# A change to a kernel

A Trainium2 kernel in Tile. Each change is traced through the code before it is run; then its result is given, and at the end why.

## The inputs

From the reference program:

~~~python
kernel_name = 'mk_flamingo_gated_d2_seqx_r4_1784e0'
~~~

The reference program's inputs, by name, type and shape:

~~~text
x: float32 [4, 512, 512]
itok_BxS_13_99985: int32 [4, 512]
ctx_2048: float32 [4, 512, 512]
g_xattn: float32 [2]
g_ffn: float32 [2]
L0_ffn_w_gate: float32 [2048, 512]
L0_ffn_w_up: float32 [2048, 512]
L0_ffn_w_down: float32 [512, 2048]
L1_xattn_gamma: float32 []
L1_ffn_gate_w: float32 [512, 64]
L1_ffn_bias: float32 [64]
L1_ffn_w_gate: float32 [64, 512, 192]
L1_ffn_w_up: float32 [64, 512, 192]
L1_ffn_w_down: float32 [64, 192, 512]
L1_ffn_ws_gate: float32 [512, 192]
L1_ffn_ws_up: float32 [512, 192]
L1_ffn_ws_down: float32 [192, 512]
~~~

## The kernel

This version passes the check below. Parts that the changes do not touch are left out, as marked.

~~~python
from collections import deque
from contextlib import ExitStack
import concourse.bass as bass
import concourse.tile as tile
from concourse import mybir
from concourse._compat import with_exitstack
from concourse.masks import make_identity, make_upper_triangular
F32 = mybir.dt.float32
BF16 = mybir.dt.bfloat16
F8 = mybir.dt.float8e4
I32 = mybir.dt.int32
AF = mybir.ActivationFunctionType
ALU = mybir.AluOpType
AX = mybir.AxisListType
PSUM = bass.MemoryType.PSUM
DRAM = bass.MemoryType.DRAM
P = 128
B, S, D = 4, 512, 512
T = B * S
NT = T // P
KC = D // P
EPS = 1e-5
NE0 = 4
PER_EXPERT = 25000 // NE0
NS = NT + NE0 - 1
FI = 2048
BLK = 32
EXP_MASK = 0x7F800000
HD = S // 8
E, TOPK, F, GRP = 64, 6, 192, 8
FH = F // 2
KGRP = 4
ROUTE_SCALE = 2.5
CAP = 2 * (512 * TOPK // E)
TP = T + CAP
BIG = 3.0e38
# ... lines 37 to 58 left out
):
    nc = tc.nc
    PE, ACT, DVE, POOL = (getattr(mybir.EngineType, e) for e in ("PE", "Activation", "DVE", "Pool"))
    keep = ctx.enter_context(tc.tile_pool(name="keep", bufs=1))
    small = ctx.enter_context(tc.tile_pool(name="small", bufs=4))
    dram = ctx.enter_context(tc.tile_pool(name="dram", bufs=1, space=DRAM))
    x_rows = dram.tile([T + P, D], F32, name="x_rows")
    h_rows = dram.tile([TP, D + E], F32, name="h_rows")
    more_rows = dram.tile([TP, D], F32, name="more_rows")
    taken = dram.tile([1 + CAP * E + T * TOPK, 1], I32, name="taken")
    def iota(name, shape, pattern, base=0, channel=0, dtype=F32, pool=keep):
        t = pool.tile(shape, dtype, name=name)
        nc.gpsimd.iota(t, pattern=pattern, base=base, channel_multiplier=channel, allow_small_or_imprecise_dtypes=True)
        return t
    tid_i = keep.tile([NT, P], I32, name="tid_i")
    nc.sync.dma_start(tid_i, tok)
    gains = keep.tile([P, 5], F32, name="gains")
# ... lines 76 to 78 left out
    ident = keep.tile([P, P], F32, name="ident")
    make_identity(nc, ident)
    before = keep.tile([P, P], F32, name="before")
    make_upper_triangular(nc, before, val=1.0, diag=False)
    ones = keep.tile([P, P], F32, name="ones")
    nc.vector.memset(ones, 1.0)
    ident_bf = keep.tile([P, P], BF16, name="ident_bf")
# ... lines 86 to 90 left out
    def after(ins, others):
        for other in others:
            tc.add_manual_dep(
                ins.ins, other.ins.name, mybir.DependencyInfo(mybir.DependencyClass.Sync, mybir.DependencyReason.DATA),
                reason="what the table holds",
            )
    def put(table, to, what, by):
        ins = nc.gpsimd.indirect_dma_start(
            out=table[:, :], out_offset=bass.IndirectOffsetOnAxis(ap=to, axis=0), in_=what, in_offset=None
        )
        for other in by[1:]:
            tc.declare_no_dep(ins.ins, other.ins, reason="rows of their own")
        after(ins, by[:1])
        by.append(ins)
    def newton(a, scale=None, small=small):
        n = a.shape[1]
        y = small.tile([P, n], F32, name="ln_y", tag=f"ln_y{n}")
        nc.vector.tensor_scalar(y.bitcast(I32), a.bitcast(I32), 1, None, ALU.logical_shift_right)
        nc.vector.tensor_scalar(y.bitcast(I32), y.bitcast(I32), -1.0, float(0x5F3759DF), ALU.mult, ALU.add)
        t = small.tile([P, n], F32, name="ln_t", tag=f"ln_t{n}")
# ... lines 111 to 117 left out
    def row_sums(pool, rows, sums, i):
        for k, f in enumerate((AF.Identity, AF.Square)):
            waste = pool.tile([P, D], F32, name="waste", bufs=1)
            nc.scalar.activation(waste, rows, f, bias=rows[:, 0:1], scale=-1.0, accum_out=sums[:, k, i : i + 1])
    def row_factors(small, sums, tiles):
        n = len(tiles)
        mean = small.tile([P, 2, n], F32, name="ln_mean", tag=f"ln_mean{n}")
        nc.vector.tensor_scalar(mean, sums, 1.0 / D, None, ALU.mult)
        a = small.tile([P, n], F32, name="ln_a", tag=f"ln_a{n}")
        nc.vector.scalar_tensor_tensor(a, mean[:, 0, :], -1.0, mean[:, 0, :], ALU.mult, ALU.mult)
        nc.vector.scalar_tensor_tensor(a, a, EPS, mean[:, 1, :], ALU.add, ALU.add)
        y = newton(a, small=small)
        shift = small.tile([P, n], F32, name="ln_shift", tag=f"ln_shift{n}")
        for i, rows in enumerate(tiles):
            nc.vector.scalar_tensor_tensor(
                shift[:, i : i + 1], mean[:, 0, i : i + 1], rows[:, 0:1], y[:, i : i + 1], ALU.subtract, ALU.mult
            )
        return [(y[:, i : i + 1], shift[:, i : i + 1]) for i in range(n)]
    def normalized(dst, rows, stats):
        scale, shift = stats
        nc.scalar.activation(dst, rows, AF.Identity, bias=shift, scale=scale)
    context_pool = tc.tile_pool(name="c_pool", bufs=1)
    cT = context_pool.__enter__().tile([P, B * KC, S], F32, name="cT")
    mx_pool = tc.tile_pool(name="mx_pool", bufs=1)
    mxp = mx_pool.__enter__()
    wgT = mxp.tile([P, KC, FI], BF16, name="wgT")
    wuT = mxp.tile([P, KC, FI], BF16, name="wuT")
    wdT = mxp.tile([P, FI // P, D], BF16, name="wdT")
    with (
        tc.tile_pool(name="l0", bufs=2) as wp,
        tc.tile_pool(name="mxw", bufs=2) as qp,
        tc.tile_pool(name="l0_few", bufs=4) as few,
        tc.tile_pool(name="c_rows", bufs=2) as cp,
        tc.tile_pool(name="ps_t", bufs=4, space=PSUM) as ps_t,
        tc.tile_pool(name="ps_m", bufs=4, space=PSUM) as ps_m,
        tc.manual_schedule(engines={PE, ACT, DVE, POOL}),
    ):
        def rows_of(w, wT, rb):
            src = qp.tile([P, 2, D], F32, name="w_src", bufs=4)
            nc.sync.dma_start(src, w[bass.ts(rb, 2 * P), :].rearrange("(j p) d -> p j d", p=P))
            def turn(q):
                q = q.rearrange("p (j d) -> p j d", j=2)
                for k in range(0, KC, 2):
                    ps = ps_t.tile([P, 2, 2, P], BF16, name="w_ps", tag="t")
                    for i in range(2):
                        for j in range(2):
                            nc.tensor.transpose(ps[:, i, j, :], q[:, j, bass.ts(k + i, P)], ident_bf)
                    nc.scalar.copy(wT[:, k : k + 2, bass.ts(rb, 2 * P)], ps.rearrange("p i j q -> p i (j q)"))
            return src.rearrange("p j d -> p (j d)"), turn
        def half_row_of_down(ob, half):
            n = FI // 2
            src = qp.tile([P, n], F32, name="w_src", bufs=4)
            nc.sync.dma_start(src, w_down[bass.ts(ob, P), bass.ts(half, n)])
            def turn(q):
                for c in range(0, n // P, 4):
                    ps = ps_t.tile([P, 4, P], BF16, name="w_ps", tag="t")
                    for i in range(4):
                        nc.tensor.transpose(ps[:, i, :], q[:, bass.ts(c + i, P)], ident_bf)
                    at = half * (n // P) + c
                    nc.scalar.copy(wdT[:, at : at + 4, bass.ts(ob, P)], ps)
            return src, turn
        blocks = [(rows_of, (w, wT, rb)) for rb in range(FI // (2 * P)) for w, wT in ((w_gate, wgT), (w_up, wuT))]
        blocks += [(half_row_of_down, (ob, half)) for ob in range(KC) for half in range(2)]
        sources, rounded = deque(), deque()
        def fetch_weights(n):
            for _ in range(n):
                if left:
                    f, args = left.popleft()
                    sources.append(f(*args))
        def quantize():
            n = 2 * D
            nb = n // BLK
            magic = 1.5 * 2.0 ** (23 - 1)
            while sources:
                src, turn = sources.popleft()
                s3 = src.rearrange("p (k b) -> p k b", b=BLK)
                top = qp.tile([P, nb], F32, name="mx_top")
                nc.vector.tensor_reduce(top, s3, AX.X, ALU.max, apply_absolute_value=True)
                yield 1.21
                nc.vector.tensor_scalar(top.bitcast(I32), top.bitcast(I32), EXP_MASK, None, ALU.bitwise_and)
                inv = qp.tile([P, nb], F32, name="mx_inv")
                nc.vector.tensor_scalar(inv.bitcast(I32), top.bitcast(I32), -1.0, float(254 << 23), ALU.mult, ALU.add)
                wide = qp.tile([P, n], BF16, name="mx_wide")
                nc.scalar.copy(wide.rearrange("p (k b) -> p k b", b=BLK), top.unsqueeze(2).to_broadcast([P, nb, BLK]))
                yield 0.36
                nc.vector.tensor_tensor(s3, s3, inv.unsqueeze(2).to_broadcast([P, nb, BLK]), ALU.mult)
                yield 1.22
                e = qp.tile([P, n], F32, name="mx_e", bufs=1)
                nc.vector.tensor_scalar(e.bitcast(I32), src.bitcast(I32), EXP_MASK, None, ALU.bitwise_and)
                yield 0.69
                nc.vector.tensor_scalar(e, e, 0.25, None, ALU.max)
                yield 0.69
                nc.vector.scalar_tensor_tensor(src, e, magic, src, ALU.mult, ALU.add)
                yield 1.22
                q = qp.tile([P, n], BF16, name="w_q", bufs=3)
                nc.vector.scalar_tensor_tensor(q, e, -magic, src, ALU.mult, ALU.add)
                fetch_weights(1)
                yield 1.22
                nc.vector.tensor_scalar(q, q, 1.5, -1.5, ALU.min, ALU.max)
                yield 0.5
                nc.vector.tensor_mul(q, q, wide)
                rounded.append((turn, q))
                yield 0.69
        left = deque(blocks)
        weights = quantize()
        def some_weights(us):
            while us > 0:
                took = next(weights, None)
                if took is None:
                    return
                us -= took
        def turn_weights():
            if rounded:
                turn, q = rounded.popleft()
                turn(q)
        def turn_context(b):
            c_sb = c_rows.popleft()
            for k in range(KC):
                ps = ps_t.tile([P, D], F32, name="cT_ps", tag="t")
                for s in range(4):
                    nc.tensor.transpose(ps[:, bass.ts(s, P)], c_sb[:, s, bass.ts(k, P)], ident)
                nc.scalar.copy(cT[:, b * KC + k, :], ps)
        zeros = cp.tile([P, D + E], F32, name="zeros", bufs=1)
        nc.vector.memset(zeros, 0.0)
        with tc.tile_pool(name="route0", bufs=1) as rp:
            fetch_weights(1)
            c_rows = deque()
            for b in range(B):
                c_sb = cp.tile([P, 4, D], F32, name="c_sb")
                nc.sync.dma_start(c_sb, cx[bass.ts(b, S), :].rearrange("(j p) d -> p j d", p=P))
                c_rows.append(c_sb)
                if b == 1:
                    fetch_weights(3)
            nc.sync.dma_start(x_rows[:T, :], x[:, :])
            nc.sync.dma_start(x_rows[T:, :], zeros[:, :D])
            nc.sync.dma_start(h_rows[T:TP, :], zeros[:CAP, :])
            nc.sync.dma_start(out[T:TP, :], zeros[:CAP, :D])
            for j in range(NT):
                nc.sync.dma_start(more_rows[bass.ts(j, P), :], zeros[:, :D])
            nc.sync.dma_start(more_rows[T:TP, :], zeros[:CAP, :D])
            taken_by = [nc.sync.dma_start(taken[1 : CAP * E + 1, :].rearrange("(s e) o -> s (e o)", e=E), unused)]
            th = keep.tile([P, 4], F32, name="th")
# ... lines 260 to 267 left out
            eid = rp.tile([NT, P], F32, name="eid")
            hit = rp.tile([NT, P], F32, name="hit")
            tid = rp.tile([NT, P], F32, name="tid")
# ... lines 271 to 275 left out
            eT_ps = ps_t.tile([P, D], F32, name="eT_ps", tag="t")
            nc.tensor.transpose(eT_ps[:, :NT], eid, ident[:NT, :NT])
            hot = rp.tile([P, NT, NE0], F32, name="hot")
# ... lines 279 to 283 left out
            rank_ps = ps_m.tile([P, NT, NE0], F32, name="rank_ps", tag="m")
            nc.tensor.matmul(rank_ps.rearrange("p j e -> p (j e)"), before, hot2, start=True, stop=True)
            tot_ps = ps_m.tile([P, NT, NE0], F32, name="tot_ps", tag="m")
# ... lines 287 to 289 left out
            scan = [rp.tile([P, NT, NE0], F32, name=f"scan{i}") for i in range(2)]
# ... lines 291 to 298 left out
            need_i = rp.tile([P, NE0], I32, name="need_i")
            nc.vector.tensor_scalar(need_i, incl[:, NT - 1, :], float(P - 1), None, ALU.add)
            nc.vector.tensor_scalar(need_i, need_i, 7, None, ALU.logical_shift_right)
            need = rp.tile([P, NE0], F32, name="need")
            nc.vector.tensor_copy(need, need_i)
            first = rp.tile([P, NE0], F32, name="first")
# ... lines 305 to 307 left out
            pos = rp.tile([P, NT, NE0], F32, name="pos")
# ... lines 309 to 314 left out
            place = rp.tile([P, NT], I32, name="place")
            place_f = rp.tile([P, NT], F32, name="place_f")
            nc.vector.tensor_reduce(place_f, pos, AX.X, ALU.add)
            nc.vector.tensor_copy(place, place_f)
            row_i = rp.tile([P, NT], I32, name="row_i")
            nc.vector.tensor_scalar(row_i, place, P - 1, None, ALU.bitwise_and)
            tile_i = rp.tile([P, NT], I32, name="tile_i")
            nc.vector.tensor_scalar(tile_i, place, 7, None, ALU.logical_shift_right)
            hot_tile = rp.tile([P, 2, NT, NS], BF16, name="hot_tile")
# ... lines 324 to 329 left out
            hot_row = rp.tile([P, NT, P], BF16, name="hot_row")
# ... lines 331 to 337 left out
            at_ps = ps_m.tile([P, 2, NS], F32, name="at_ps", tag="m")
            for j in range(NT):
                nc.tensor.matmul(at_ps, hot_row[:, j, :], hot_tile[:, :, j, :], start=j == 0, stop=j == NT - 1)
            own = rp.tile([1, NS], F32, name="own")
            own1 = rp.tile([1, NS], F32, name="own1")
# ... lines 343 to 346 left out
            owner = keep.tile([1, NS], I32, name="owner")
            nc.vector.tensor_scalar(owner, own, float(KC), None, ALU.mult)
            at = rp.tile([P, 2, NS], F32, name="at")
            nc.vector.tensor_copy(at, at_ps)
            number = rp.tile([P, NS], F32, name="number")
            nc.vector.scalar_tensor_tensor(number, at[:, 1, :], float(P), at[:, 0, :], ALU.mult, ALU.add)
            pad = rp.tile([P, NS], F32, name="pad")
            nc.vector.scalar_tensor_tensor(pad, at[:, 1, :], 0.0, pad_no, ALU.is_equal, ALU.mult)
            to_row = keep.tile([P, NS], I32, name="to_row")
            nc.vector.scalar_tensor_tensor(to_row, number, float(-P), pad, ALU.add, ALU.add)
            from_row = keep.tile([P, NS], I32, name="from_row")
            nc.vector.tensor_scalar(from_row, to_row, float(T - 1), None, ALU.min)
        tg_x0, tg_x1, tg_f0, tg_f1 = (th[:, i : i + 1] for i in range(4))
        factors = keep.tile([P, 4], F32, name="factors")
# ... lines 361 to 365 left out
        stages = [{} for _ in range(NS)]
        XS = 11
        def take(i):
            xs = wp.tile([P, D], F32, name="xs", bufs=XS)
            nc.gpsimd.indirect_dma_start(
                out=xs[:, :],
                out_offset=None,
                in_=x[:, :],
                in_offset=bass.IndirectOffsetOnAxis(ap=from_row[:, i : i + 1], axis=0),
            )
            stages[i]["x"] = xs
        def normal(i):
            h = wp.tile([P, D], F32, name="h")
            normalized(h, stages[i].pop("x"), stages[i].pop("stats"))
            stages[i]["h"] = h
        def turned(i, what, name):
            a = stages[i].pop(what)
            ps = ps_t.tile([P, KC, P], F32, name="l0_ps", tag="t")
            for k in range(KC):
                nc.tensor.transpose(ps[:, k, :], a[:, bass.ts(k, P)], ident)
            aT = wp.tile([P, KC, P], F32, name=name)
            nc.scalar.copy(aT, ps)
            stages[i][name] = aT
        def times_context(i, what, name):
# ... lines 390 to 396 left out
            ps = ps_m.tile([P, D], F32, name="l0_mm", tag="m")
# ... lines 398 to 402 left out
        def squashed(i):
            s = wp.tile([P, D], F32, name="s")
            nc.scalar.activation(s, stages[i]["z"], AF.Silu)
            stages[i]["s"] = s
        def gated(i):
            s = stages[i]["s"]
            nc.vector.tensor_mul(s, s, stages[i].pop("z"))
        def add_rows(i):
            y_sb = wp.tile([P, D], F32, name="y_sb")
            nc.scalar.mul(y_sb, stages[i].pop("y"), tg_x0)
            nc.gpsimd.indirect_dma_start(
                out=x_rows[:, :],
                out_offset=bass.IndirectOffsetOnAxis(ap=to_row[:, i : i + 1], axis=0),
                in_=y_sb[:, :],
                in_offset=None,
                compute_op=ALU.add,
            )
        groups = [[0], [1, 2], [3, 4, 5, 6], [7, 8, 9, 10], [11, 12, 13, 14], [15, 16, 17, 18]]
        group_of = {i: g for g in groups for i in g}
        def sums_of(i):
            if i < NS:
                g = group_of[i]
                if i == g[0]:
                    stages[i]["sums"] = few.tile([P, 2, len(g)], F32, name="ln_sums", tag=f"ln_sums{len(g)}")
                row_sums(wp, stages[i]["x"], stages[g[0]]["sums"], i - g[0])
        def factors_from(i):
            if i < NS and group_of[i][0] == i:
                g = group_of[i]
                for j, s in zip(g, row_factors(few, stages[i].pop("sums"), [stages[j]["x"] for j in g])):
                    stages[j]["stats"] = s
# ... lines 433 to 447 left out
        for i in range(-2, NS):
            if i >= 0:
                turned(i, "s", "sT")
            if i + 2 < NS:
                turned(i + 2, "h", "hT")
            waiting = len(rounded)
            if waiting:
                turn_weights()
# ... lines 456 to 468 left out
            if i >= 0:
                add_rows(i)
                if i + XS < NS:
                    take(i + XS)
            sums_of(i + 7)
            some_weights(3.6)
            factors_from(i + 4)
        while rounded or sources:
            some_weights(8.0)
            turn_weights()
    with (
        tc.tile_pool(name="ffn", bufs=2) as fp,
        tc.tile_pool(name="ffn_few", bufs=4) as few,
        tc.tile_pool(name="ps_g", bufs=4, space=PSUM) as ps_g,
        tc.tile_pool(name="ps_a", bufs=2, space=PSUM) as ps_a,
        tc.tile_pool(name="ps_h", bufs=1, space=PSUM) as ps_h,
        tc.tile_pool(name="ps_y", bufs=1, space=PSUM) as ps_y,
        tc.manual_schedule(engines={PE, ACT, DVE, POOL}),
    ):
        stages = [{} for _ in range(NT)]
        def load(j):
            xt = fp.tile([P, D], F32, name="xt", bufs=9)
            nc.sync.dma_start(xt, x_rows[bass.ts(j, P), :])
            stages[j]["x"] = xt
        def block_scales(j, what, n):
            nb = n // BLK
            src = stages[j][what]
            s3 = src.rearrange("p (k b) -> p k b", b=BLK)
            top = fp.tile([P, nb], F32, name="mx_top", tag=f"mx_top{nb}")
            nc.vector.tensor_reduce(top, s3, AX.X, ALU.max, apply_absolute_value=True)
            nc.vector.tensor_scalar(top.bitcast(I32), top.bitcast(I32), EXP_MASK, None, ALU.bitwise_and)
            inv = fp.tile([P, nb], F32, name="mx_inv", tag=f"mx_inv{nb}")
            nc.vector.tensor_scalar(inv.bitcast(I32), top.bitcast(I32), -1.0, float(250 << 23), ALU.mult, ALU.add)
            wide = fp.tile([P, n], BF16, name="mx_wide", tag=f"mx_wide{n}")
            nc.scalar.copy(wide.rearrange("p (k b) -> p k b", b=BLK), top.unsqueeze(2).to_broadcast([P, nb, BLK]))
            stages[j]["mx", what] = inv, wide
        def block_round(j, what, n):
            nb = n // BLK
            src = stages[j].pop(what)
            inv, wide = stages[j].pop(("mx", what))
            q = fp.tile([P, n], F8, name="mx_q", tag=f"mx_q{n}", bufs=1)
            nc.vector.tensor_tensor(
                q.rearrange("p (k b) -> p k b", b=BLK), src.rearrange("p (k b) -> p k b", b=BLK),
                inv.unsqueeze(2).to_broadcast([P, nb, BLK]), ALU.mult, saturate=False,
            )
            most = 7.5 / 64.0
            c = fp.tile([P, n], BF16, name="mx_c", tag=f"mx_c{n}")
            nc.vector.tensor_scalar(c, q, most, -most, ALU.min, ALU.max)
            nc.vector.tensor_tensor(c, c, wide, ALU.mult)
            stages[j]["q", what] = c
        def normal(j):
            h = fp.tile([P, D], F32, name="h")
            normalized(h, stages[j].pop("x"), stages[j].pop("stats"))
            stages[j]["h"] = h
        def turned(j, what, n, pool, dst, at):
            q = stages[j].pop(("q", what))
            ps = pool.tile([P, n // P, P], BF16, name="q_ps", tag=f"q_ps{n}")
            for c in range(n // P):
                nc.tensor.transpose(ps[:, c, :], q[:, bass.ts(c, P)], ident_bf)
            nc.scalar.copy(dst[:, at : at + n // P, :], ps)
        def turned_rows(j):
            hT = fp.tile([P, KC, P], BF16, name="hT")
            turned(j, "h", D, ps_h, hT, 0)
            stages[j]["hT"] = hT
        def turned_hidden(j, half):
            if half == 0:
                stages[j]["iT"] = fp.tile([P, FI // P, P], BF16, name="iT")
            n = FI // 2
            turned(j, ("a", half), n, ps_a, stages[j]["iT"], half * (n // P))
        def gate_up(j, c):
            hT = stages[j]["hT"]
            got = []
            for wT in (wgT, wuT):
                ps = ps_g.tile([P, 512], F32, name="gu", tag="g")
                for k in range(KC):
                    nc.tensor.matmul(ps, hT[:, k, :], wT[:, k, bass.ts(c, 512)], start=k == 0, stop=k == KC - 1)
                got.append(ps)
            stages[j]["gu", c] = got
        def silu(j, c):
            half = c // 2
            if c % 2 == 0:
                stages[j]["a", half] = fp.tile([P, FI // 2], F32, name="inter")
            part = stages[j]["a", half][:, bass.ts(c % 2, 512)]
            nc.scalar.activation(part, stages[j]["gu", c][0], AF.Silu, scale=16.0)
        def times_up(j, c):
            part = stages[j]["a", c // 2][:, bass.ts(c % 2, 512)]
            nc.vector.tensor_mul(part, part, stages[j].pop(("gu", c))[1])
        def down(j):
            iT = stages[j].pop("iT")
            y = ps_y.tile([P, D], F32, name="y")
            for c in range(FI // P):
                nc.tensor.matmul(y, iT[:, c, :], wdT[:, c, :], start=c == 0, stop=c == FI // P - 1)
            stages[j]["y"] = y
        def add_rows(j):
            y_sb = fp.tile([P, D], F32, name="y_sb")
            nc.scalar.mul(y_sb, stages[j].pop("y"), tg_f0_256)
            nc.gpsimd.dma_start(x_rows[bass.ts(j, P), :], y_sb, accum_op=ALU.add)
        groups = [[0], [1, 2, 3], [4, 5, 6, 7], [8, 9, 10, 11], [12, 13, 14, 15]]
        group_of = {j: g for g in groups for j in g}
        def sums_of(j):
            if j < NT:
                g = group_of[j]
                if j == g[0]:
                    stages[j]["sums"] = few.tile([P, 2, len(g)], F32, name="ln_sums", tag=f"ln_sums{len(g)}")
                row_sums(fp, stages[j]["x"], stages[g[0]]["sums"], j - g[0])
        def factors_from(j):
            if j < NT and group_of[j][0] == j:
                g = group_of[j]
                for t, s in zip(g, row_factors(few, stages[j].pop("sums"), [stages[t]["x"] for t in g])):
                    stages[t]["stats"] = s
        half_n = FI // 2
        for j in range(8):
            load(j)
        sums_of(0)
        factors_from(0)
        normal(0)
        for j in range(1, 4):
            sums_of(j)
        block_scales(0, "h", D)
        block_round(0, "h", D)
        factors_from(1)
        normal(1)
        turned_rows(0)
        gate_up(0, 0)
        silu(0, 0)
        gate_up(0, 1)
        silu(0, 1)
        for j in range(4, 6):
            sums_of(j)
        for j in range(NT):
            more = j + 1 < NT
            if j:
                turned_hidden(j - 1, 1)
            times_up(j, 0)
            times_up(j, 1)
            gate_up(j, 2)
            silu(j, 2)
            block_scales(j, ("a", 0), half_n)
            block_round(j, ("a", 0), half_n)
            gate_up(j, 3)
            silu(j, 3)
            if j:
                down(j - 1)
            if j + 8 < NT:
                load(j + 8)
            sums_of(j + 6)
            if j + 2 < NT:
                normal(j + 2)
            if more:
                block_scales(j + 1, "h", D)
                block_round(j + 1, "h", D)
            if j:
                add_rows(j - 1)
            if more:
                turned_rows(j + 1)
            turned_hidden(j, 0)
            if more:
                gate_up(j + 1, 0)
                silu(j + 1, 0)
            times_up(j, 2)
            times_up(j, 3)
            block_scales(j, ("a", 1), half_n)
            if more:
                gate_up(j + 1, 1)
                silu(j + 1, 1)
            block_round(j, ("a", 1), half_n)
            factors_from(j + 3)
        turned_hidden(NT - 1, 1)
# ... lines 637 to 639 left out
    ew = ctx.enter_context(tc.tile_pool(name="ew", bufs=8, side="right"))
    loaded = {}
    def load_expert(e, ew):
        gu = ew.tile([P, 2, KC, F], F32, name="e_gu", tag="e_gu")
        nc.sync.dma_start(gu[:, 0, :, :], e_gate[e].rearrange("(p k) f -> p k f", k=KC))
        nc.sync.dma_start(gu[:, 1, :, :], e_up[e].rearrange("(p k) f -> p k f", k=KC))
        dn = ew.tile([FH, 2, D], F32, name="e_dn")
        nc.sync.dma_start(dn, e_down[e].rearrange("(p c) d -> p c d", c=2))
        loaded[e] = gu, dn, ew
    moe = ctx.enter_context(tc.tile_pool(name="moe", bufs=1, side="right"))
    shared_a = moe.tile([P, NT, F], F32, name="shared_a")
    shared_dn = moe.tile([FH, 2, D], F32, name="shared_dn")
    bias_sb = moe.tile([P, E], F32, name="bias_sb")
    counts = [moe.tile([P, E], F32, name=f"count{i}") for i in range(2)]
    at_pool = tc.tile_pool(name="at", bufs=2)
    tp = at_pool.__enter__()
    with (
        tc.tile_pool(name="rt", bufs=2, side="right") as ap,
        tc.tile_pool(name="ps_s", bufs=2, space=PSUM) as ps_s,
        tc.tile_pool(name="ps_u", bufs=2, space=PSUM) as ps_t,
        tc.tile_pool(name="ps_o", bufs=2, space=PSUM) as ps_m,
        tc.manual_schedule(engines={PE, ACT, DVE}),
    ):
        tiles = [{} for _ in range(NT)]
        first_w = ap.tile([P, KC, E + 2 * F], F32, name="first_w", bufs=1)
        def fetch(j):
            c = tp.tile([P, D], F32, name="c_tile", bufs=3)
            nc.sync.dma_start(c, cx[bass.ts(j, P), :])
            tiles[j]["c"] = c
        def fetch_rows(j):
            xt = ap.tile([P, D], F32, name="x_tile", bufs=6)
            nc.sync.dma_start(xt, x_rows[bass.ts(j, P), :])
            tiles[j]["x"] = xt
        def spread_of(mv, j):
            st = small.tile([P, 6], F32, name="st")
            nc.vector.bn_stats(st, tiles[j]["x"])
            nc.vector.bn_aggr(mv, st)
        groups = [[0, 1], [2, 3], [4, 5, 6, 7], [8, 9, 10, 11], [12, 13, 14, 15]]
        group_of = {j: g for g in groups for j in g}
        def query_moments(j):
            g = group_of[j]
            n = len(g)
            if j == g[0]:
                tiles[j]["mv"] = small.tile([P, n, 2], F32, name="mv", tag=f"mv{n}")
# ... lines 684 to 687 left out
            a = small.tile([P, n], F32, name="ln_a", tag=f"ln_a{n}")
            nc.vector.tensor_scalar(a, mv[:, :, 1], EPS, None, ALU.add)
            y = newton(a, 1.0 / HD**0.5)
            shift = small.tile([P, n], F32, name="q_shift", tag=f"q_shift{n}")
# ... lines 692 to 694 left out
        def query(j):
            q = tp.tile([P, D], F32, name="q")
            normalized(q, tiles[j]["x"], tiles[j].pop("first"))
            tiles[j].update(
                q=q,
                pT=[tp.tile([P, KC, D], F32, name=f"pT{h}", bufs=1) for h in range(2)],
                sums=tp.tile([P, KC, 2], F32, name="sums"),
            )
        def scores(j, i):
            t = tiles[j]
            s = ps_s.tile([P, 2, D], F32, name="at_s")
            for h in range(2):
                rows = bass.ts(h, HD)
                nc.tensor.matmul(s[:, h, :], t["q"][rows, bass.ts(i, P)], t["c"][rows, :], start=True, stop=True)
            t["s", i] = s
        def highest(j, i):
            low = small.tile([P, 2], F32, name="low")
            nc.vector.tensor_reduce(low, tiles[j]["s", i], AX.X, ALU.max, negate=True)
            tiles[j]["low", i] = low
        def weights(j, i):
            t = tiles[j]
            s, low = t.pop(("s", i)), t.pop(("low", i))
            p = tp.tile([P, 2, D], F32, name="p", bufs=3)
            for h in range(2):
                nc.scalar.activation(
                    p[:, h, :], s[:, h, :], AF.Exp, bias=low[:, h : h + 1], accum_out=t["sums"][:, i, h : h + 1]
                )
            t["p", i] = p
        def turned(j, i):
            p = tiles[j].pop(("p", i))
            for h in range(2):
                ps = ps_t.tile([P, KC, P], F32, name="p_ps", tag="t")
                for k in range(KC):
                    nc.tensor.transpose(ps[:, k, :], p[:, h, bass.ts(k, P)], ident)
                nc.scalar.copy(tiles[j]["pT"][h][:, :, bass.ts(i, P)], ps)
        def over_sums(j):
            over = tp.tile([P, KC, 2], F32, name="over")
            nc.vector.reciprocal(over, tiles[j].pop("sums"))
            tiles[j]["over"] = over
        def spread_sums(j):
            over = tiles[j].pop("over")
            ps = ps_m.tile([P, KC, P], F32, name="over_ps", tag="m")
            for i in range(KC):
                for h in range(2):
                    nc.tensor.matmul(
                        ps[bass.ts(h, HD), i, :], over[:, i, h : h + 1].to_broadcast([P, HD]), ident,
                        start=True, stop=True,
                    )
            r = ap.tile([P, D], F32, name="r")
            nc.scalar.mul(r, ps.rearrange("p i n -> p (i n)"), tg_at)
            tiles[j]["r"] = r
        def bank(among, n, name):
            if among:
                return ps_m.tile([P, n], F32, name=name, tag="m")
            return ps_s.tile([P, 2, D], F32, name="at_s")[:, 0, :n]
        def values(j):
            pT = tiles[j].pop("pT")
            o = bank(j < NT - 1, D, "at_o")
            for k in range(KC):
                for h in range(2):
                    nc.tensor.matmul(
                        o[bass.ts(h, HD), :], cT[:, j // 4 * KC + k, bass.ds((j % 4) * P + h * HD, HD)], pT[h][:, k, :],
                        start=k == 0, stop=k == KC - 1,
                    )
            tiles[j]["o"] = o
        def weighted(j):
            r = tiles[j]["r"]
            nc.vector.tensor_mul(r, tiles[j].pop("o"), r)
        def attended(j):
# ... lines 764 to 766 left out
            mv = small.tile([P, 2], F32, name="r_mv")
            spread_of(mv, j)
            a = small.tile([P, 1], F32, name="r_a")
            nc.vector.tensor_scalar(a, mv[:, 1:2], EPS, None, ALU.add)
            y = small.tile([P, 1], F32, name="r_y")
# ... lines 772 to 774 left out
            t = small.tile([P, 1], F32, name="r_t")
# ... lines 776 to 781 left out
        def row(j):
            hw = ap.tile([P, D + E], F32, name="hw")
            m, r = tiles[j].pop("second")
            nc.vector.tensor_scalar(
                hw[:, :D].rearrange("q (k p) -> q p k", p=P), tiles[j].pop("x").rearrange("q (p k) -> q p k", k=KC),
                m, r, ALU.subtract, ALU.mult,
            )
            tiles[j]["hw"] = hw
        def turned_row(j):
            ps = ps_t.tile([P, KC, P], F32, name="h_ps", tag="t")
            for k in range(KC):
                nc.tensor.transpose(ps[:, k, :], tiles[j]["hw"][:, bass.ts(k, P)], ident)
            hT = ap.tile([P, KC, P], F32, name="hT", bufs=1)
            nc.scalar.copy(hT, ps)
            tiles[j]["hT"] = hT
        def first_layer(j):
            hT = tiles[j].pop("hT")
            ps = bank(j < NT - 2, E + 2 * F, "first_ps")
            for k in range(KC):
                nc.tensor.matmul(ps, hT[:, k, :], first_w[:, k, :], start=k == 0, stop=k == KC - 1)
            tiles[j]["first_ps"] = ps
        def squashed(j):
            ps = tiles[j]["first_ps"]
            score = ap.tile([P, E], F32, name="score")
            nc.scalar.activation(score, ps[:, :E], AF.Exp, scale=-1.0)
            nc.scalar.activation(shared_a[:, j, :], ps[:, E : E + F], AF.Tanh, scale=0.5)
            tiles[j]["score"] = score
        def shared_hidden(j):
            ps, a = tiles[j].pop("first_ps"), shared_a[:, j, :]
            nc.vector.scalar_tensor_tensor(a, a, 1.0, ps[:, E : E + F], ALU.add, ALU.mult)
            nc.vector.tensor_mul(a, a, ps[:, E + F :])
        def groups_of(j):
# ... lines 814 to 816 left out
            by = ap.tile([P, E], F32, name="by")
            nc.vector.tensor_add(by, score, bias_sb)
            best = ap.tile([P, GRP, 8], F32, name="best")
            for g in range(GRP):
                nc.vector.max(best[:, g, :], by[:, bass.ts(g, E // GRP)])
            grp = ap.tile([P, GRP + 8 - KGRP], F32, name="grp")
            nc.vector.memset(grp[:, GRP:], -BIG)
            nc.vector.tensor_add(grp[:, :GRP], best[:, :, 0], best[:, :, 1])
            top = ap.tile([P, 8], F32, name="top")
# ... lines 826 to 828 left out
            ok = ap.tile([P, GRP], F32, name="ok")
            nc.vector.tensor_scalar(ok, grp[:, :GRP], BIG, None, ALU.is_equal)
            not_ok = ap.tile([P, GRP], F32, name="not_ok")
            nc.vector.tensor_scalar(not_ok, ok, 1.0, BIG / 2, ALU.subtract, ALU.mult)
            tiles[j].update(by=by, ok=ok, not_ok=not_ok)
        def experts_of(j):
            t = tiles[j]
            by, ok, not_ok = t.pop("by"), t.pop("ok"), t.pop("not_ok")
            cand = ap.tile([P, E + 8 - TOPK], F32, name="cand")
# ... lines 838 to 842 left out
            top = ap.tile([P, 8], F32, name="top")
# ... lines 844 to 846 left out
            chosen = ap.tile([P, E], F32, name="chosen", bufs=3)
            nc.vector.tensor_scalar(chosen, cand[:, :E], BIG, None, ALU.is_equal)
            total = small.tile([P, 1], F32, name="total")
# ... lines 850 to 853 left out
        def counted(j):
            chosen = tiles[j]["chosen"]
            pool, tag = (ps_m, "m") if j < NT - 3 else (ps_t, "t")
            at_ps = pool.tile([P, E], F32, name="at_ps", tag=tag)
            nc.tensor.matmul(at_ps, before, chosen, start=True, stop=j == 0)
            if j > 0:
                nc.tensor.matmul(at_ps, ones, counts[j % 2], start=False, stop=True)
            tiles[j]["at"] = at_ps
        def kept(j):
            t = tiles[j]
            hw, chosen = t.pop("hw"), t["chosen"]
            w = hw[:, D:]
            nc.gpsimd.tensor_scalar(w, w, t.pop("total"), w_gain, ALU.mult, ALU.mult)
            (nc.sync if j < NT - 2 else nc.scalar).dma_start(h_rows[bass.ts(j, P), :], hw)
            if j == 0:
                nc.gpsimd.tensor_copy(counts[1], chosen)
            elif j < NT - 1:
                nc.gpsimd.tensor_add(counts[(j + 1) % 2], counts[j % 2], chosen)
        def slots(j):
            at_ps, chosen = tiles[j].pop("at"), tiles[j].pop("chosen")
            fits = ap.tile([P, E], F32, name="fits")
            nc.vector.scalar_tensor_tensor(fits, at_ps, float(CAP), chosen, ALU.is_lt, ALU.mult)
            place = ap.tile([P, E], F32, name="place")
            nc.vector.scalar_tensor_tensor(place, at_ps, float(E), expert_no, ALU.mult, ALU.add)
            nc.vector.tensor_mul(place, place, fits)
            to = ap.tile([P, 8], F32, name="to")
            nc.vector.max(to, place)
            none = ap.tile([P, TOPK], F32, name="none")
            nc.vector.scalar_tensor_tensor(none, to[:, :TOPK], 0.0, spare[:, j, :], ALU.is_equal, ALU.mult)
            to_i = ap.tile([P, TOPK], I32, name="to_i")
            nc.vector.tensor_add(to_i, none, to[:, :TOPK])
            tiles[j]["to"] = to_i
        def noted(j, which):
            for i in which:
                put(taken, tiles[j]["to"][:, i : i + 1], token_no[:, j : j + 1], taken_by)
# ... lines 889 to 902 left out
        def do(f, t, *args):
            if 0 <= t < NT:
                f(t, *args)
# ... lines 906 to 956 left out
        ew2 = ctx.enter_context(tc.tile_pool(name="ew2", bufs=6))
# ... lines 958 to 985 left out
    with (
        tc.tile_pool(name="ex", bufs=2) as xp,
        tc.tile_pool(name="ew3", bufs=1, side="right") as ew3,
        tc.tile_pool(name="ps_g", bufs=3, space=PSUM) as ps_t,
        tc.tile_pool(name="ps_e", bufs=5, space=PSUM) as ps_m,
    ):
        idx = xp.tile([CAP, E], I32, name="idx", bufs=1)
        after(nc.scalar.dma_start(idx, taken[1 : CAP * E + 1, :].rearrange("(s e) o -> s (e o)", e=E)), taken_by)
        tables = out, more_rows
        LAST = 3
        gathered = {}
        def gather(e):
            g = xp.tile([CAP, D + E], F32, name="xg", bufs=6)
            nc.gpsimd.indirect_dma_start(
                out=g[:, :],
                out_offset=None,
                in_=h_rows[:, :],
                in_offset=bass.IndirectOffsetOnAxis(ap=idx[:, e : e + 1], axis=0),
            )
            gathered[e] = g
        def turn(e):
            g = gathered.pop(e)
            ps = ps_t.tile([P, KC, CAP], F32, name="g_ps", tag="t")
            for k in range(KC):
                nc.tensor.transpose(ps[:, k, :], g[:, bass.ts(k, P)], ident[:CAP, :CAP])
            gT = xp.tile([P, KC, CAP], F32, name="gT", bufs=3)
            nc.vector.tensor_copy(gT, ps)
            return g, gT
        def hidden(e, g, gT):
            gu = loaded[e][0]
            ps = ps_m.tile([CAP, 2, F], F32, name="gu_ps", tag="m")
            for k in range(KC):
                nc.tensor.matmul(ps, gT[:, k, :], gu[:, :, k, :], start=k == 0, stop=k == KC - 1)
            s = xp.tile([CAP, F], F32, name="s")
            nc.scalar.activation(s, ps[:, 0, :], AF.Silu)
            a = xp.tile([CAP, F], F32, name="a")
# ... lines 1022 to 1026 left out
        def turn_hidden(a):
            ps = ps_t.tile([FH, 2, CAP], F32, name="ea_ps", tag="t")
            for c in range(2):
                nc.tensor.transpose(ps[:, c, :], a[:, bass.ts(c, FH)], ident[:CAP, :CAP])
            aT = xp.tile([FH, 2, CAP], F32, name="eaT")
            nc.vector.tensor_copy(aT, ps)
            return aT
        def finish(e, aT):
            _, dn, held = loaded.pop(e)
            y = ps_m.tile([CAP, D], F32, name="e_y", tag="m")
            for c in range(2):
                nc.tensor.matmul(y, aT[:, c, :], dn[:, c, :], start=c == 0, stop=c == 1)
            o = xp.tile([CAP, D], F32, name="e_o", bufs=4)
# ... lines 1040 to 1050 left out
        AHEAD = 6
# ... lines 1052 to 1055 left out
        turned = {0: turn(0), 1: turn(1)}
        acts = {0: hidden(0, *turned.pop(0))}
        for e in range(E):
# ... lines 1059 to 1066 left out
            if e == E - LAST:
                rest = []
                for held in (ew, ew, ew, ew, ew2, ew2):
                    rest.append(held.tile([P, 3, D], F32, name="rest", tag="e_gu"))
                for j in range(NT):
                    nc.sync.dma_start(rest[j // 3][:, j % 3, :], more_rows[bass.ts(j, P), :])
        def turn_shared(j):
            ps = ps_t.tile([FH, 2, P], F32, name="a_ps", tag="t")
            for c in range(2):
                nc.tensor.transpose(ps[:, c, :], shared_a[:, j, bass.ts(c, FH)], ident)
            aT = xp.tile([FH, 2, P], F32, name="aT")
            nc.scalar.copy(aT, ps)
            return aT
        aT = turn_shared(0)
        for j in range(NT):
            y = ps_m.tile([P, D], F32, name="sh_y", tag="m")
# ... lines 1083 to 1088 left out
_INS = ['x', 'itok_BxS_13_99985', 'ctx_2048', 'g_xattn', 'g_ffn', 'L0_ffn_w_gate', 'L0_ffn_w_up', 'L0_ffn_w_down',
        'L1_xattn_gamma', 'L1_ffn_gate_w', 'L1_ffn_bias', 'L1_ffn_w_gate', 'L1_ffn_w_up', 'L1_ffn_w_down',
        'L1_ffn_ws_gate', 'L1_ffn_ws_up', 'L1_ffn_ws_down']
_SHAPES = {'x': (T, D), 'itok_BxS_13_99985': (NT, P), 'ctx_2048': (T, D), 'L1_xattn_gamma': (1,)}
def kernel(**inputs):
# ... lines 1094 to 1100 left out
    for name in _INS:
# ... lines 1102 to 1104 left out
        args.append(nc.dram_tensor(f"in_{name}_dram", a.shape, _mybir.dt.from_np(a.dtype), kind="ExternalInput").ap())
    args.append(nc.dram_tensor("out_0_dram", (TP, D), _mybir.dt.float32, kind="ExternalOutput").ap())
# ... lines 1107 to 1111 left out
~~~

## The check

Each version is built for the chip and then run in the instruction-level simulator with its race detector on. The run must end, and the outputs must be finite and agree with the reference within bounds. A version can fail by a data race, a semaphore race, a deadlock, NaN or inf, wrong values, a read of memory that it has not written, or a refusal by the build. The simulator fills memory that was never written with NaN and refuses most reads of bytes that still belong to an earlier tile. Tile gives a tile its slot at its first write; tiles of one tag take their slots in the order in which the code first writes them, while other ready work may be reordered; a deadlock over slots is found when the kernel is built. The race detector takes semaphore waits and drains, with what follows from them, as order. Queue order serves between TensorE's matmuls and transposes, except in the row-tile case below; on another engine it does not order a compute instruction's write after an earlier compute instruction's read, whatever the distance. It also counts as data races, when nothing orders them, two engines on one PSUM bank and 32-partition quadrant, reads included; two matmuls from different row tiles of one tiling mode into one bank and quadrant; and two Pool instructions in which different Q7 cores both read or both write the same 16 partitions, the cores being counted from each operand's start partition. A wait on an engine's compute instruction covers its earlier compute instructions. Most reads of SBUF or PSUM bytes last written under another tensor's name are refused, padding included.

## Change 1, to the kernel above

~~~diff
--- before.py
+++ after.py
@@ -153,31 +153,28 @@
         tc.manual_schedule(engines={PE, ACT, DVE, POOL}),
     ):
         def rows_of(w, wT, rb):
-            src = qp.tile([P, 2, D], F32, name="w_src", bufs=4)
-            nc.sync.dma_start(src, w[bass.ts(rb, 2 * P), :].rearrange("(j p) d -> p j d", p=P))
-            def turn(q):
-                q = q.rearrange("p (j d) -> p j d", j=2)
-                for k in range(0, KC, 2):
-                    ps = ps_t.tile([P, 2, 2, P], BF16, name="w_ps", tag="t")
-                    for i in range(2):
-                        for j in range(2):
-                            nc.tensor.transpose(ps[:, i, j, :], q[:, j, bass.ts(k + i, P)], ident_bf)
-                    nc.scalar.copy(wT[:, k : k + 2, bass.ts(rb, 2 * P)], ps.rearrange("p i j q -> p i (j q)"))
+            src = qp.tile([P, 4, D], F32, name="w_src", bufs=3)
+            nc.sync.dma_start(src, w[bass.ts(rb, 4 * P), :].rearrange("(j p) d -> p j d", p=P))
+            def turn(q, part):
+                q = q.rearrange("p (j d) -> p j d", j=4)
+                ps = ps_t.tile([P, 2, 4, P], BF16, name="w_ps", tag="t")
+                k = 2 * part
+                for i in range(2):
+                    for j in range(4):
+                        nc.tensor.transpose(ps[:, i, j, :], q[:, j, bass.ts(k + i, P)], ident_bf)
+                nc.scalar.copy(wT[:, k : k + 2, bass.ts(rb, 4 * P)], ps.rearrange("p i j q -> p i (j q)"))
             return src.rearrange("p j d -> p (j d)"), turn
-        def half_row_of_down(ob, half):
-            n = FI // 2
-            src = qp.tile([P, n], F32, name="w_src", bufs=4)
-            nc.sync.dma_start(src, w_down[bass.ts(ob, P), bass.ts(half, n)])
-            def turn(q):
-                for c in range(0, n // P, 4):
-                    ps = ps_t.tile([P, 4, P], BF16, name="w_ps", tag="t")
-                    for i in range(4):
-                        nc.tensor.transpose(ps[:, i, :], q[:, bass.ts(c + i, P)], ident_bf)
-                    at = half * (n // P) + c
-                    nc.scalar.copy(wdT[:, at : at + 4, bass.ts(ob, P)], ps)
+        def row_of_down(ob):
+            src = qp.tile([P, FI], F32, name="w_src", bufs=3)
+            nc.sync.dma_start(src, w_down[bass.ts(ob, P), :])
+            def turn(q, part):
+                ps = ps_t.tile([P, 8, P], BF16, name="w_ps", tag="t")
+                for i in range(8):
+                    nc.tensor.transpose(ps[:, i, :], q[:, bass.ts(8 * part + i, P)], ident_bf)
+                nc.scalar.copy(wdT[:, bass.ts(part, 8), bass.ts(ob, P)], ps)
             return src, turn
-        blocks = [(rows_of, (w, wT, rb)) for rb in range(FI // (2 * P)) for w, wT in ((w_gate, wgT), (w_up, wuT))]
-        blocks += [(half_row_of_down, (ob, half)) for ob in range(KC) for half in range(2)]
+        blocks = [(rows_of, (w, wT, rb)) for rb in range(FI // (4 * P)) for w, wT in ((w_gate, wgT), (w_up, wuT))]
+        blocks += [(row_of_down, (ob,)) for ob in range(KC)]
         sources, rounded = deque(), deque()
         def fetch_weights(n):
             for _ in range(n):
@@ -185,7 +182,7 @@
                     f, args = left.popleft()
                     sources.append(f(*args))
         def quantize():
-            n = 2 * D
+            n = 4 * D
             nb = n // BLK
             magic = 1.5 * 2.0 ** (23 - 1)
             while sources:
@@ -193,43 +190,45 @@
                 s3 = src.rearrange("p (k b) -> p k b", b=BLK)
                 top = qp.tile([P, nb], F32, name="mx_top")
                 nc.vector.tensor_reduce(top, s3, AX.X, ALU.max, apply_absolute_value=True)
-                yield 1.21
+                yield 2.3
                 nc.vector.tensor_scalar(top.bitcast(I32), top.bitcast(I32), EXP_MASK, None, ALU.bitwise_and)
                 inv = qp.tile([P, nb], F32, name="mx_inv")
                 nc.vector.tensor_scalar(inv.bitcast(I32), top.bitcast(I32), -1.0, float(254 << 23), ALU.mult, ALU.add)
-                wide = qp.tile([P, n], BF16, name="mx_wide")
+                wide = qp.tile([P, n], BF16, name="mx_wide", bufs=1)
                 nc.scalar.copy(wide.rearrange("p (k b) -> p k b", b=BLK), top.unsqueeze(2).to_broadcast([P, nb, BLK]))
-                yield 0.36
+                yield 0.4
                 nc.vector.tensor_tensor(s3, s3, inv.unsqueeze(2).to_broadcast([P, nb, BLK]), ALU.mult)
-                yield 1.22
+                yield 2.3
                 e = qp.tile([P, n], F32, name="mx_e", bufs=1)
                 nc.vector.tensor_scalar(e.bitcast(I32), src.bitcast(I32), EXP_MASK, None, ALU.bitwise_and)
-                yield 0.69
+                yield 1.25
                 nc.vector.tensor_scalar(e, e, 0.25, None, ALU.max)
-                yield 0.69
+                yield 1.25
                 nc.vector.scalar_tensor_tensor(src, e, magic, src, ALU.mult, ALU.add)
-                yield 1.22
-                q = qp.tile([P, n], BF16, name="w_q", bufs=3)
+                yield 2.3
+                q = qp.tile([P, n], BF16, name="w_q")
                 nc.vector.scalar_tensor_tensor(q, e, -magic, src, ALU.mult, ALU.add)
                 fetch_weights(1)
-                yield 1.22
+                yield 2.3
                 nc.vector.tensor_scalar(q, q, 1.5, -1.5, ALU.min, ALU.max)
-                yield 0.5
+                yield 0.7
                 nc.vector.tensor_mul(q, q, wide)
-                rounded.append((turn, q))
-                yield 0.69
+                rounded.extend([(turn, q, 0), (turn, q, 1)])
+                yield 1.25
         left = deque(blocks)
         weights = quantize()
+        credit = [0.0]
         def some_weights(us):
-            while us > 0:
+            credit[0] += us
+            while credit[0] > 0:
                 took = next(weights, None)
                 if took is None:
                     return
-                us -= took
+                credit[0] -= took
         def turn_weights():
             if rounded:
-                turn, q = rounded.popleft()
-                turn(q)
+                turn, q, part = rounded.popleft()
+                turn(q, part)
         def turn_context(b):
             c_sb = c_rows.popleft()
             for k in range(KC):
@@ -247,7 +246,7 @@
                 nc.sync.dma_start(c_sb, cx[bass.ts(b, S), :].rearrange("(j p) d -> p j d", p=P))
                 c_rows.append(c_sb)
                 if b == 1:
-                    fetch_weights(3)
+                    fetch_weights(2)
             nc.sync.dma_start(x_rows[:T, :], x[:, :])
             nc.sync.dma_start(x_rows[T:, :], zeros[:, :D])
             nc.sync.dma_start(h_rows[T:TP, :], zeros[:CAP, :])
@@ -530,11 +529,16 @@
             hT = fp.tile([P, KC, P], BF16, name="hT")
             turned(j, "h", D, ps_h, hT, 0)
             stages[j]["hT"] = hT
-        def turned_hidden(j, half):
-            if half == 0:
-                stages[j]["iT"] = fp.tile([P, FI // P, P], BF16, name="iT")
-            n = FI // 2
-            turned(j, ("a", half), n, ps_a, stages[j]["iT"], half * (n // P))
+        def turned_hidden(j):
+            iT = fp.tile([P, FI // P, P], BF16, name="iT")
+            q = stages[j].pop(("q", "a"))
+            n = FI // P // 2
+            for half in range(2):
+                ps = ps_a.tile([P, n, P], BF16, name="q_ps", tag="q_ps")
+                for c in range(n):
+                    nc.tensor.transpose(ps[:, c, :], q[:, bass.ts(half * n + c, P)], ident_bf)
+                nc.scalar.copy(iT[:, bass.ts(half, n), :], ps)
+            stages[j]["iT"] = iT
         def gate_up(j, c):
             hT = stages[j]["hT"]
             got = []
@@ -545,13 +549,12 @@
                 got.append(ps)
             stages[j]["gu", c] = got
         def silu(j, c):
-            half = c // 2
-            if c % 2 == 0:
-                stages[j]["a", half] = fp.tile([P, FI // 2], F32, name="inter")
-            part = stages[j]["a", half][:, bass.ts(c % 2, 512)]
+            if c == 0:
+                stages[j]["a"] = fp.tile([P, FI], F32, name="inter")
+            part = stages[j]["a"][:, bass.ts(c, 512)]
             nc.scalar.activation(part, stages[j]["gu", c][0], AF.Silu, scale=16.0)
         def times_up(j, c):
-            part = stages[j]["a", c // 2][:, bass.ts(c % 2, 512)]
+            part = stages[j]["a"][:, bass.ts(c, 512)]
             nc.vector.tensor_mul(part, part, stages[j].pop(("gu", c))[1])
         def down(j):
             iT = stages[j].pop("iT")
@@ -576,7 +579,6 @@
                 g = group_of[j]
                 for t, s in zip(g, row_factors(few, stages[j].pop("sums"), [stages[t]["x"] for t in g])):
                     stages[t]["stats"] = s
-        half_n = FI // 2
         for j in range(8):
             load(j)
         sums_of(0)
@@ -593,47 +595,50 @@
         silu(0, 0)
         gate_up(0, 1)
         silu(0, 1)
+        times_up(0, 0)
+        gate_up(0, 2)
+        silu(0, 2)
+        times_up(0, 1)
+        gate_up(0, 3)
+        silu(0, 3)
         for j in range(4, 6):
             sums_of(j)
+        block_scales(1, "h", D)
+        block_round(1, "h", D)
+        turned_rows(1)
         for j in range(NT):
+            times_up(j, 2)
+            times_up(j, 3)
+            block_scales(j, "a", FI)
             more = j + 1 < NT
-            if j:
-                turned_hidden(j - 1, 1)
-            times_up(j, 0)
-            times_up(j, 1)
-            gate_up(j, 2)
-            silu(j, 2)
-            block_scales(j, ("a", 0), half_n)
-            block_round(j, ("a", 0), half_n)
-            gate_up(j, 3)
-            silu(j, 3)
+            if more:
+                gate_up(j + 1, 0)
+                silu(j + 1, 0)
+                gate_up(j + 1, 1)
+                silu(j + 1, 1)
             if j:
                 down(j - 1)
+            block_round(j, "a", FI)
             if j + 8 < NT:
                 load(j + 8)
-            sums_of(j + 6)
             if j + 2 < NT:
                 normal(j + 2)
-            if more:
-                block_scales(j + 1, "h", D)
-                block_round(j + 1, "h", D)
+            sums_of(j + 6)
             if j:
                 add_rows(j - 1)
             if more:
-                turned_rows(j + 1)
-            turned_hidden(j, 0)
-            if more:
-                gate_up(j + 1, 0)
-                silu(j + 1, 0)
-            times_up(j, 2)
-            times_up(j, 3)
-            block_scales(j, ("a", 1), half_n)
-            if more:
-                gate_up(j + 1, 1)
-                silu(j + 1, 1)
-            block_round(j, ("a", 1), half_n)
+                times_up(j + 1, 0)
+                times_up(j + 1, 1)
+                gate_up(j + 1, 2)
+                silu(j + 1, 2)
+                gate_up(j + 1, 3)
+                silu(j + 1, 3)
+            turned_hidden(j)
+            if j + 2 < NT:
+                block_scales(j + 2, "h", D)
+                block_round(j + 2, "h", D)
+                turned_rows(j + 2)
             factors_from(j + 3)
-        turned_hidden(NT - 1, 1)
         down(NT - 1)
         add_rows(NT - 1)
     mx_pool.__exit__(None, None, None)
~~~

### Trace

1. Hunks in order.
- `rows_of`: `w_src` becomes `[P, 4, D]` F32 (8 KiB, bufs 3), and `turn(q, part)` fills one `w_ps` `[P, 2, 4, P]` BF16 in tag `t`.
- `row_of_down`: one 8 KiB row, with 8 transposes per part into `wdT`.
- `blocks`: 4·2 + 4 = 12 sources instead of 16 + 8 = 24.
- `quantize`: n = 2048, nb = 64; `mx_wide` bufs 1, `w_q` bufs 2, two entries in `rounded` per source.
- `credit` carries overshoot; `turn_weights` passes `part`.
- Prefetch is 1 + 2 sources.
- FFN: `turned_hidden(j)` covers both halves, tag `q_ps` in `ps_a`; `inter` is `[P, FI]`; the key is `"a"`.
- The prologue and main loop are reordered: `h` work runs two tiles ahead and gate/up of tile j+1 runs inside iteration j.

2. Shapes and indices of the weight transposes. For rows, rb is 0..3 and `bass.ts(rb, 4 * P)` covers 0..2047 of `FI`. Part 0 writes k 0..1 and part 1 writes k 2..3, so all of `KC` = 4 is covered. The copy source, "p i (j q)", is [2, 512] and so is its target. For down, part 0 writes chunks 0..7 and part 1 chunks 8..15 of `wdT`, with ob 0..3 covering D. Every destination element has one writer. Quantization blocks of 32 run along the same axis as before, so the numbers are unchanged.

3. PSUM size. `w_ps` holds 1024 BF16 values, 2048 bytes, exactly one bank; hidden `q_ps` is `[P, 8, P]` BF16, the same. The Trainium skill gives a 2 KiB bank and lets a transpose write its input dtype. The innermost runs are 128 elements, even and word-aligned. Banks in the FFN: 4 + 2 + 1 + 1 = 8. They fit.

4. Does `w_src` with 3 slots block? One source is fetched before `c_sb`, two more at b == 1: three tiles, three slots. The fourth comes from `fetch_weights(1)`, written after `nc.vector.scalar_tensor_tensor(q, e, -magic, src, ...)`, the last reader of source 0. Its DMA needs only that DVE instruction, which is already issued. The same holds for every later fetch.

5. `mx_wide` bufs 1: the ACT copy for source n+1 waits for `nc.vector.tensor_mul(q, q, wide)` of source n, which is earlier in DVE order, and DVE's wait on that copy comes later. No cycle. `mx_e` was already single.

6. `w_q` bufs 2: can DVE stop on the third q while PE cannot reach the turns of the first? One source costs 14.05 of budget; the third q is first written near 2·14.05 + 9.8 = 37.9, while q0's two parts are listed at 14.05. That leaves 23.85 of budget for two turns; the visible budget is 3.6 per iteration, with one visible turn per iteration. Calls in the left-out lines 433-447 and 456-468 may raise either rate. Before, a fourth 1024-wide q needed the first turned, at 7.8 per source, a similar demand; `credit` lowers the average spending by removing overshoot. No cycle follows from printed lines.

7. Tail: `while rounded or sources` calls `some_weights(8.0)` and one turn. Could it leave with the last source popped but unfinished? A source takes 14.05, and the previous source's two parts keep the loop alive through the following call. If the previous source finishes with little budget left over, about 8 more follows and then `rounded` may be empty: the last `wdT` block would be unwritten. This requires `rounded` to have no backlog and the main loop to have stopped in that phase. The twelve sources cost 168.6, visible loop calls give 21·3.6 = 75.6, and the remaining calls are in left-out lines. The old loop had the same form of exit. The phase cannot be computed; this stays a real doubt.

8. Space in the first phase. Growth: `w_src` +8 KiB, `mx_e` +4, `w_q` +2, `mx_wide` 0, small tiles +0.5, in all 14.5 KiB. Large visible residents: `cT` 32 KiB, the three weights 48, `xs` 22, other printed `wp` tiles about 22, `qp` 45, `cp` 18.25, adding to about 187 KiB, plus `keep`, `small`, `few` and `route0`, which include left-out tiles. Against about 208 KiB this may be tight, but the sum cannot be formed from the printed lines. The second phase grows by about 21 KiB from a much smaller base and fits.

9. FFN gate banks (`ps_g` bufs 4, two per `gate_up`). Prologue: (0,0) and (0,1) take four; `times_up(0, 0)` frees two before (0,2), `times_up(0, 1)` before (0,3). Iteration 0: `times_up(0, 2)` and `(0, 3)` precede `gate_up(1, 0)` and `(1, 1)`; `times_up(1, 0)` and `(1, 1)` precede (1,2) and (1,3). Iteration 7 repeats this for tiles 7 and 8. At j = 15 only `times_up(15, 2)` and `(15, 3)` remain. Each producer is issued before the waiter.

10. Cross-engine cycle? DVE in iteration j runs times_up, block scales, `block_round(j)`, then times_up of j+1. `block_round` needs `wide`, copied on ACT before `silu(j+1, 0)`. ACT's `add_rows(j-1)` needs `down(j-1)`, which on PE follows `gate_up(j+1, 1)`, whose banks are freed by `times_up(j, 3)`. The chain only points backward in issue order.

11. Slots: `hT`, 2 bufs: `turned_rows(j+2)` reuses the slot of tile j, whose last reader `gate_up(j, 3)` is in iteration j-1 (prologue for 0). `h`: `normal(j+2)` needs `block_round(j, "h")`, done in iteration j-2 or the prologue. `inter`: `silu(j+1, 0)` needs `block_round(j-1, "a")`, the previous iteration. `iT`: tile j is read by `down(j)` in iteration j+1. `ps_y`: `add_rows(j-1)` precedes the next `down`. All release in time.

12. Reads before writes. `normal(2)` uses `factors_from(1)`. `normal(4)` at j = 2 uses `factors_from(4)` at the end of j = 1, after `sums_of(7)`. Tile 8 needs sums 8..11, the last at j = 5, and `factors_from(8)` ends j = 5. Tile 12: `sums_of(15)` at j = 9, factors the same iteration. `xt` for j+6 was loaded in iteration j-2 and is popped only by `normal`. Keys `("q", "a")` and `("mx", "a")` match. After the loop `down(NT - 1)` finds `iT` 15.

13. PSUM collisions: ACT reads `gu` bank 0 of a pair and DVE bank 1; they are separate tiles. `turned_hidden` uses two tiles. Tile orders PE write against ACT copy.

14. Nothing certain was found. The riskiest spots are the tail loop exit and SBUF room in the first phase, both partly in left-out lines. The riskiest new access, `gate_up(j+1, 2)` into recycled banks, is closed by `times_up(j + 1, 0)` above it. A pass is expected, with a build refusal for space or an unwritten weight block as the residual risks.

Verdict before the run: it passes the check (chance of passing: 66 in 100).

### Result

The version read memory that it had not written, or went out of bounds.

~~~text
RuntimeError: Attempt to read data for sbuf tensor wdT_107 (id: 19) accessed memory that's partially uninitialized
~~~

## Trying a fix

Step 7 found it: the uninitialized part of `wdT_107` is the last block, whose source had left `sources` while `rounded` ran empty, so the tail loop ended. The repair keeps a source queued until both its parts are in `rounded`; then the existing loop condition suffices.

~~~diff
--- before.py
+++ after.py
@@ -187,5 +187,5 @@
             magic = 1.5 * 2.0 ** (23 - 1)
             while sources:
-                src, turn = sources.popleft()
+                src, turn = sources[0]
                 s3 = src.rearrange("p (k b) -> p k b", b=BLK)
                 top = qp.tile([P, nb], F32, name="mx_top")
@@ -215,4 +215,5 @@
                 nc.vector.tensor_mul(q, q, wide)
                 rounded.extend([(turn, q, 0), (turn, q, 1)])
+                sources.popleft()
                 yield 1.25
         left = deque(blocks)
~~~

`sources` now stays non-empty until both parts of its head stand in `rounded`, so the tail loop cannot end before the twelfth block is turned. Fetches append behind the head, and tile sizes and counts stay. The build already accepted space and slots; the patch only adds the last steps and turns. The risk is a fault in the second phase, which the stopped read hid, or a left-out line that tests `sources`. Chance of passing: 88 in 100.

The patched version passed the check.

The run confirms that the read of `wdT` is cured: peeking at `sources[0]` keeps the loop's test true until both parts stand in `rounded`, with no order added and no part of the change given up. The message names no block. Three sources are fetched ahead and each item fetches one more, so `sources` can be empty with an item in hand only at the twelfth, a block of `wdT`. The phase in which the main loop stopped rests on left-out lines. Nothing was run on a chip.

## Why change 1 failed

The rule comes from the code: a drain loop may end only when no item is queued, in progress or waiting to be turned. With the pop at the start of an item, which both versions have, the two deques show the first and the last of these, not the second.

Before the change the old yields summed to 7.8 per source, below the 8.0 of one tail call, so a call always completed the source in hand; with a backlog at entry, which left-out lines set, `rounded` stayed nonempty to the end. At 14.05 a call can complete none; here the turns had emptied `rounded` while the last source was in hand.

A chip would be harmed: the matmul would use SBUF bytes that this kernel never wrote (not run).

The trace in hindsight. Step 7 found the exit, set "The old loop had the same form of exit" against it, and left it as a doubt. The form was equal, the numbers were not. The comparison of a source's full cost with 8.0 could be made from printed lines, before and after the change; it should have outweighed the unknown phase and led step 14 away from a pass.

Step 8's second-phase growth is also off: `inter` +8 KiB, `mx_wide` +4, `mx_c` +4, `mx_q` +1 and small tiles +0.5 give 17.5, not about 21. Its room doubt is settled by the runs: the build took the version, and the patched version, with the same tiles, passed. Step 6 lists the first q's parts at 14.05, but `rounded.extend` stands before the last `yield 1.25`, so they are listed once 12.8 is charged, which leaves 25.1 rather than 23.85.

To carry over. When a change makes a generator's work item larger, compare its full cost with the budget of the drain loop's call, and check that the loop's condition still sees an item already popped but not yet queued as finished.
